# Spreading the late head pairs' index matmuls over steps 3 and 4 of the attention loop, with the code copy on ScalarE moved later

A Trainium2 kernel in raw Bass, reviewed for correctness before it was run.

## The reference

~~~python
import numpy as np
import jax
import jax.numpy as jnp
def _softmax(x, axis=-1):
    return jax.nn.softmax(x, axis=axis)
def _gelu(x):
    return jax.nn.gelu(x, approximate=True)
def _silu(x):
    return jax.nn.silu(x)
def _sigmoid(x):
    return jax.nn.sigmoid(x)
def _layernorm(x, axis=-1, eps=1e-05):
    m = jnp.mean(x, axis=axis, keepdims=True)
    v = jnp.var(x, axis=axis, keepdims=True)
    return (x - m) / jnp.sqrt(v + eps)
def _scatter_add(tgt, idx, src, axis=0):
    return tgt.at[idx].add(src)
def _segment_sum(src, seg, n):
    return jax.ops.segment_sum(src, seg, n)
kernel_name = 'mk_adaln_d1_jaxref_r8_40161d'
def setup_inputs(seed: int=0):
    np.random.seed(seed)
    _w = jnp.asarray
    def _L0_attn_setup():
        import jax, jax.numpy as jnp
        import numpy as np
        B, L, E, H = (4, 128, 128, 16)
        D = E // H
        SPARSITY = 0.4
        NEG_INF = jnp.float32(-1e+30)
        key = jax.random.key(seed)
        ks = jax.random.split(key, 8)
        s = 0.02
        return {'hidden_states': jax.random.normal(ks[0], (B, L, E), jnp.float32), 'qkv_w': jax.random.normal(ks[1], (3 * E, E), jnp.float32) * s, 'qkv_b': jax.random.normal(ks[2], (3 * E,), jnp.float32) * s, 'r_w1': jax.random.normal(ks[3], (E // 4, E), jnp.float32) * s, 'r_b1': jax.random.normal(ks[4], (E // 4,), jnp.float32) * s, 'r_w2': jax.random.normal(ks[5], (H, E // 4), jnp.float32) * s, 'r_b2': jax.random.normal(ks[6], (H,), jnp.float32) * s}
    _L0_attn_in = _L0_attn_setup()
    def _L0_ffn_setup():
        import jax, jax.numpy as jnp
        import numpy as np
        B, T, D, E = (4, 128, 128, 8)
        HD = 4 * D
        key = jax.random.key(seed)
        k1, k2, k3, k4 = jax.random.split(key, 4)
        std = 0.5 * D ** (-0.5)
        bound = 3.0 ** 0.5 * std
        x = jax.random.normal(k1, (B, T, D), dtype=jnp.float32)
        router_w = jax.random.normal(k2, (E, D), dtype=jnp.float32) * 0.02
        expert_fc = jax.random.uniform(k3, (E, D, HD), dtype=jnp.float32, minval=-bound, maxval=bound)
        expert_proj = jax.random.normal(k4, (E, D, HD), dtype=jnp.float32) * 0.02
        return {'x': x, 'router_w': router_w, 'expert_fc': expert_fc, 'expert_proj': expert_proj}
    _L0_ffn_in = _L0_ffn_setup()
    _L0_c = _w((lambda *s: np.random.randn(*s).astype(np.float32) * 0.05)(1, 128))
    _L0_wmod = _w((lambda *s: np.random.randn(*s).astype(np.float32) * 0.05)(128, 6 * 128) * 128 ** (-0.5))
    _d = {'L0_attn_hidden_states': _L0_attn_in['hidden_states'], 'L0_attn_qkv_w': _L0_attn_in['qkv_w'], 'L0_attn_qkv_b': _L0_attn_in['qkv_b'], 'L0_attn_r_w1': _L0_attn_in['r_w1'], 'L0_attn_r_b1': _L0_attn_in['r_b1'], 'L0_attn_r_w2': _L0_attn_in['r_w2'], 'L0_attn_r_b2': _L0_attn_in['r_b2'], 'L0_ffn_router_w': _L0_ffn_in['router_w'], 'L0_ffn_expert_fc': _L0_ffn_in['expert_fc'], 'L0_ffn_expert_proj': _L0_ffn_in['expert_proj'], 'L0_c': _L0_c, 'L0_wmod': _L0_wmod}
    _x0 = _d['L0_attn_hidden_states']
    _d['L0_attn_hidden_states'] = jax.random.normal(jax.random.fold_in(jax.random.key(seed), 1), (1, 2048, 128), dtype=_x0.dtype)
    del _x0
    return _d
def reference(L0_attn_hidden_states, L0_attn_qkv_w, L0_attn_qkv_b, L0_attn_r_w1, L0_attn_r_b1, L0_attn_r_w2, L0_attn_r_b2, L0_ffn_router_w, L0_ffn_expert_fc, L0_ffn_expert_proj, L0_c, L0_wmod):
    def _L0_attn_ref(hidden_states, qkv_w, qkv_b, r_w1, r_b1, r_w2, r_b2):
        import jax, jax.numpy as jnp
        import numpy as np
        B, L, E, H = (4, 128, 128, 16)
        D = E // H
        SPARSITY = 0.4
        NEG_INF = jnp.float32(-1e+30)
        bsz, tgt_len, embed_dim = hidden_states.shape
        qkv = (hidden_states @ qkv_w.T + qkv_b).reshape(bsz, tgt_len, 3, H, D)
        qkv = jnp.transpose(qkv, (2, 0, 3, 1, 4))
        q, k, v = (qkv[0], qkv[1], qkv[2])
        h1 = jax.nn.relu(hidden_states @ r_w1.T + r_b1)
        routing_logits = jax.nn.sigmoid(h1 @ r_w2.T + r_b2)
        routing_scores = jax.nn.sigmoid(routing_logits)
        attn = jnp.einsum('bhqd,bhkd->bhqk', q, k) / jnp.sqrt(jnp.float32(D))
        k_keep = max(1, int(tgt_len * SPARSITY))
        rs_t = jnp.transpose(routing_scores, (0, 2, 1))
        _, top_idx = jax.lax.top_k(rs_t, k_keep)
        keep = jnp.zeros((bsz, H, tgt_len), dtype=bool)
        keep = keep.at[jnp.arange(bsz)[:, None, None], jnp.arange(H)[None, :, None], top_idx].set(True)
        sparse = jnp.where(keep[:, :, None, :], attn, NEG_INF)
        w = jax.nn.softmax(sparse.astype(jnp.float32), axis=-1).astype(q.dtype)
        out = jnp.einsum('bhqk,bhkd->bhqd', w, v)
        out = jnp.transpose(out, (0, 2, 1, 3)).reshape(bsz, tgt_len, embed_dim)
        return out
    def _L0_ffn_ref(x, router_w, expert_fc, expert_proj):
        import jax, jax.numpy as jnp
        import numpy as np
        B, T, D, E = (4, 128, 128, 8)
        HD = 4 * D
        logits = jnp.einsum('btd,ed->bte', x, router_w)
        probs = jax.nn.softmax(logits, axis=-1)
        expert_ids = jnp.argmax(probs, axis=-1)
        mask = jax.nn.one_hot(expert_ids, E, dtype=x.dtype)
        h = jnp.einsum('btd,edh->ebth', x, expert_fc)
        h = jnp.square(jax.nn.relu(h))
        out_e = jnp.einsum('ebth,edh->ebtd', h, expert_proj)
        output = jnp.einsum('ebtd,bte->btd', out_e, mask)
        return output
    x = L0_attn_hidden_states
    mod = (_silu(L0_c) @ L0_wmod).reshape(L0_c.shape[0], 6, 1, -1)
    sa, ca, ga, sb, cb, gb = (mod[:, 0], mod[:, 1], mod[:, 2], mod[:, 3], mod[:, 4], mod[:, 5])
    ga = (2 * (ga >= 0) - 1) * jnp.maximum(jnp.abs(ga), 0.25)
    gb = (2 * (gb >= 0) - 1) * jnp.maximum(jnp.abs(gb), 0.25)
    h = _layernorm(x, axis=-1) * (1 + ca) + sa
    x = x + ga * _L0_attn_ref(h, L0_attn_qkv_w, L0_attn_qkv_b, L0_attn_r_w1, L0_attn_r_b1, L0_attn_r_w2, L0_attn_r_b2)
    h = _layernorm(x, axis=-1) * (1 + cb) + sb
    x = x + gb * _L0_ffn_ref(h, L0_ffn_router_w, L0_ffn_expert_fc, L0_ffn_expert_proj)
    return x
_drawn_inputs = setup_inputs
def setup_inputs(seed=0):
    import zlib
    import numpy as np
    out = dict(_drawn_inputs(seed))
    spreads = {}
    factors = {'L0_attn_qkv_w': 8.0,
     'L0_attn_qkv_b': 8.0,
     'L0_attn_r_w1': 8.0,
     'L0_attn_r_b1': 8.0,
     'L0_attn_r_w2': 8.0}
    for name, (base, spread) in spreads.items():
        noise = np.random.default_rng([zlib.crc32(name.encode()), seed]).standard_normal(out[name].shape)
        drawn = base * np.exp(spread * noise) if base else spread * noise
        out[name] = jnp.asarray(drawn.astype(out[name].dtype))
    for name, factor in factors.items():
        out[name] = (out[name] * factor).astype(out[name].dtype)
    return out
~~~

## The kernel before

This version passed the check below.

Parts that the change does not touch are left out, as marked.

~~~python
import itertools
from contextlib import ExitStack
import concourse.bass as bass
from concourse import mybir
P = 128
F32 = mybir.dt.float32
BF16 = mybir.dt.bfloat16
FP16 = mybir.dt.float16
I32 = mybir.dt.int32
U32 = mybir.dt.uint32
ALU = mybir.AluOpType
ACT = mybir.ActivationFunctionType
AX = mybir.AxisListType
L = 2048
E = 128
H = 16
D = E // H
KEEP = int(L * 0.4)
NT = L // P
NP = H // 2
RH = E // 4
EPS = 1e-5
REM = KEEP - 6 * P
GAP = P - REM
BLOCKS = 7
STEPS = 13
SHARED = 6
EARLY = 7
NOT_KEPT = 1023.0
PARTS = 3
KROWS = 6 * D
SROWS = KROWS + PARTS
KTCOLS = 7 * P
ROWS = 32
GROUPS = P // ROWS
CODES = GROUPS * BLOCKS
NQ = 4
CHUNK = L // NQ
NCH = NP * NQ
UPC = 16
LEAD = 28
KSTEPS = 7
RING = 3
GATHER_FROM = [0, 0, 0] + [NQ * (i - 2) + 1 for i in range(3, NP)]
TURN_AFTER = 7
ODD_AFTER, ODD_TURN_AFTER = 7, 9
AHEAD = 5
LIST_BESIDE = {NQ * (i - 3) + 3: i for i in range(AHEAD, NP)}
# ... lines 49 to 57 left out
ORDER = unit_order()
NU = len(ORDER)
LAST = [max(u for u in range(NU) if ORDER[u][0] == n) for n in range(NCH)]
def ring_table():
    ring = [("unit", u) for u in range(LEAD)]
    for n in range(NCH):
        for j in range(UPC):
            if j == TURN_AFTER and n % NQ == 1 and n // NQ + 1 < NP:
                ring.append(("turn", n // NQ + 1))
            if LEAD + UPC * n + j < NU:
                ring.append(("unit", LEAD + UPC * n + j))
    return ring
RING_USE = ring_table()
RING_AT = {use: pos for pos, use in enumerate(RING_USE)}
NE = 8
HD = 4 * E
SLOT_TILES = NT + NE - 1
FETCH = 8
RSQRT_FROM = float(0x5f3759df)
NOBODY = float(1 << 20)
OFFSET = (1 << 23) // P
ROUNDS = 11
CHUNKS = 8
CT = L // CHUNKS
# ... lines 82 to 123 left out
def build(nc, x, w_q, w_kv, b_q, b_kv, w_r1, b_r1, w_r2, b_r2, c_col, wmod, w_route, w_fc, w_proj, const, out):
    _, at = constants()
    NCONST = const.shape[1]
    q_parts_dram = nc.dram_tensor("q_parts_dram", (H, PARTS, D, L), BF16, kind="Internal").ap()
    kv_dram = nc.dram_tensor("kv_dram", (L * H, 2 * D), F32, kind="Internal").ap()
    rows_dram = nc.dram_tensor("rows_dram", (L, 2 * E), F32, kind="Internal").ap()
    with ExitStack() as ctx:
        def sb(name, shape, dt=F32):
            return ctx.enter_context(nc.sbuf_tensor(name, shape, dt))
        def ps(name, shape, dt=F32):
            return ctx.enter_context(nc.psum_tensor(name, shape, dt))
        def sem(name):
            return ctx.enter_context(nc.semaphore(name))
        X = sb("X", [P, NT, E])
        C = sb("C", [P, NCONST])
        WQ = sb("WQ", [P, E])
        WKV = sb("WKV", [P, 2 * E])
# ... lines 141 to 143 left out
        WMOD = sb("WMOD", [P, 6 * E])
        BQ = sb("BQ", [P, 1])
        BG = sb("BG", [P, NP, STEPS, 2 * D])
# ... lines 147 to 162 left out
        XN = sb("XN", [P, NT, E])
        HT = sb("HT", [P, SLOT_TILES * P])
# ... lines 165 to 167 left out
        QP = sb("QP", [P, PARTS, L], BF16)
        WE = sb("WE", [P, NE, 2 * HD])
        KV = sb("KV", [P, NT, 2 * E])
# ... lines 171 to 185 left out
        ABUF = sb("ABUF", [P, 2112])
# ... lines 187 to 193 left out
        G = sb("G", [P, 2, STEPS, 2 * D])
        KR = sb("KR", [P, 2, 2, STEPS, D])
        KS = sb("KS", [P, 2, STEPS, 64], BF16)
        RS = sb("RS", [P, 2, P], BF16)
        VS = sb("VS", [P, 2, STEPS, 32])
        KT = sb("KT", [P, 2, KTCOLS], BF16)
        QS = sb("QS", [P, 2, L], BF16)
# ... lines 201 to 203 left out
        NM = sb("NM", [P, 2, PARTS, 4])
        NMB = NM[:, :, :, :].rearrange("p e a t -> p (e a t)").bitcast(BF16)
        MT = sb("MT", [2 * PARTS * 4, 2, P], BF16)
        PR = sb("PR", [P, KSTEPS, 1024])
# ... lines 208 to 212 left out
        OS = sb("OS", [P, 512])
        SUMS = sb("SUMS", [P, P])
        OTS = sb("OTS", [P, 2, NT, 32])
        REC = sb("REC", [P, 2, NT, 2])
        AT = XN
# ... lines 218 to 222 left out
        WROUTE = sb("WROUTE", [P, NE])
        lowerb = sb("lowerb", [P, P], BF16)
        onesb = sb("onesb", [P, P], BF16)
        LM = sb("LM", [P, 4, NT])
        LE = sb("LE", [P, 6, P])
        OHB = sb("OHB", [P, NE * NT], BF16)
        CUM = sb("CUM", [P, 1 + NE * NT])
        EN = sb("EN", [P, 6, NE])
        SLB = sb("SLB", [P, NE, NT])
        SLC = sb("SLC", [P, NE, NT])
# ... lines 233 to 242 left out
        TE = sb("TE", [P, SLOT_TILES, NE])
        TEF = sb("TEF", [P, SLOT_TILES])
        TEI = sb("TEI", [P, SLOT_TILES + 1], I32)
        X2 = X[:, :, :]
        XN2 = ABUF[:, 0:NT * E].rearrange("p (t e) -> p t e", e=E)
        GAT = KV[:, :, 0:E]
        HS = KV[:, :, :]
        at_lane = QS[:, 0, :].bitcast(FP16).rearrange("p (t q) -> p t q", q=P)
        H2T = AT[:, :, :].rearrange("p t e -> p (t e)")
        YS = flat[:, 0:SLOT_TILES * P].rearrange("p (t e) -> p t e", e=E)
        WB = flat[:, 3072:5120].rearrange("p (b c) -> p b c", b=2)
        RELU = flat[:, 5120:7168].rearrange("p (k c) -> p k c", k=2)
        RL, R2 = RELU[:, 0, :].rearrange("p (a c) -> p a c", a=2), RELU[:, 1, :].rearrange("p (a c) -> p a c", a=2)
        WFC, WPROJ = WB[:, :, 0:HD], WB[:, :, HD:]
        ST = ps("ST", [P, 2, 1024])
        SC = ps("SC", [P, RING, 512])
        OP = ps("OP", [P, 512])
        MP, MI = SC[:, 1, :], SC[:, 2, :]
# ... lines 261 to 342 left out
        q_done = sem("q_done")
        idx_mm = sem("idx_mm")
        columns_late = sem("columns_late")
        rows_copied = sem("rows_copied")
# ... lines 347 to 353 left out
        sum_done = sem("sum_done")
        sum_copied = sem("sum_copied")
        otr_done = sem("otr_done")
        o_copied = sem("o_copied")
# ... lines 358 to 407 left out
        def _(sp):
# ... lines 409 to 444 left out
            for n in range(NCH):
                if n % NQ == 0 and 1 <= n // NQ < NP - 1:
                    sp.wait_ge(st_filled, KSTEPS * n)
                    load_q(n // NQ + 1)
# ... lines 449 to 459 left out
        def _(pool):
# ... lines 461 to 500 left out
            pool.wait_ge(bias_in, 16)
            def gathers(i, tiles=range(STEPS), fetched=gathered):
                pool.wait_ge(idx_ready, i + 1)
                if i >= 2:
                    pool.wait_ge(v_ready, i)
                    pool.wait_ge(o_norm, 2 * (i - 2))
                for s in tiles:
                    if i >= 2:
                        pool.wait_ge(exp_done, KSTEPS * GATHER_FROM[i] + 2 * s + 1)
# ... lines 510 to 567 left out
            def columns(i):
                done = 3 * (i - AHEAD)
                pool.wait_ge(idx_mm, i - AHEAD + 1)
                pool.wait_ge(v_ready, i - 1)
                by_code_of = B1[:, i % AHEAD].rearrange("p t e c -> p (t e) c")
# ... lines 573 to 637 left out
        def _(act):
# ... lines 639 to 666 left out
            for part in range(PARTS):
                for g in range(4):
                    act.wait_ge(q_done, 4 * part + g + 1)
                    nc.scalar.activation(QP[:, part, 512 * g:512 * g + 512],
                                         ST[:, g // 2, 512 * (g % 2):512 * (g % 2) + 512],
                                         ACT.Identity, bias=BQ[:, 0:1]).then_inc(q_ready, 1)
            def copy_codes(i):
                act.wait_ge(idx_mm, i + 1)
                if i >= 2:
                    act.wait_ge(row_mm, i - 1)
                nc.scalar.activation(by_code[:, i % 2, :], tokens_of(i)[0], ACT.Copy).then_inc(code_copied, 1)
            def copy_rows(i):
                act.wait_ge(row_mm, i + 1)
                if i > AHEAD:
                    act.wait_ge(idx_ready, i)
                nc.scalar.activation(rows16[:, :], tokens_of(i)[1], ACT.Copy, scale=float(H)).then_inc(rows_copied, 1)
            for i in range(AHEAD):
                copy_codes(i)
            act.wait_ge(ktr_odd, 1)
            nc.scalar.activation(KT[64:128, 0, :], OP[:, :].bitcast(BF16)[64:128, 0:KTCOLS], ACT.Copy)\
                .then_inc(kt_odd, 1)
            def copy_mt(n):
                act.wait_ge(mtr_done, n + 1)
                if n >= 2:
                    act.wait_ge(mrow, 32 * (n - 1))
                nc.scalar.activation(MT[:, n % 2, :], turned_m(n), ACT.Copy).then_inc(mt_ready, 1)
            def copy_kt(i):
                act.wait_ge(ktr_done, i)
                nc.scalar.activation(KT[:, i % 2, :], bank16(RING_AT["turn", i])[:, 0:KTCOLS], ACT.Copy)\
                    .then_inc(kt_ready, 1)
            def copy_o(n):
                act.wait_ge(pv_done, 4 * (n + 1))
                if n >= 1:
                    act.wait_ge(sum_done, n)
                nc.scalar.activation(OS[:, :], OP[:, :], ACT.Copy).then_inc(o_copied, 1)
            def copy_sum(n):
                act.wait_ge(sum_done, n + 1)
                if n >= 1:
                    act.wait_ge(otr_done, n)
                nc.scalar.activation(SUMS[:, :], summed(n), ACT.Copy).then_inc(sum_copied, 1)
            def copy_ot(n):
                i, c = n // NQ, n % NQ
                act.wait_ge(otr_done, n + 1)
                if i >= 2:
                    act.wait_ge(o_norm, 2 * (i - 1))
                nc.scalar.activation(OTS[:, i % 2, 4 * c:4 * c + 4, :].rearrange("p t c -> p (t c)"), turned_o(n),
                                     ACT.Copy).then_inc(ot_ready, 1)
            def weights(n, k, weighed):
                act.wait_ge(st_filled, KSTEPS * n + k + 1)
                if n >= 1:
                    act.wait_ge(pv_done, 4 * (n - 1) + weighed)
                cols = 512 if k == 3 else 1024
                nc.scalar.activation(PR[:, k, 0:cols], ST[:, (KSTEPS * n + k) % 2, 0:cols], ACT.Exp,
                                     scale=float(D) ** -0.5).then_inc(exp_done, 1)
            copy_mt(0)
            act.wait_ge(mt_ready, 1)
            act.dma_start(QS[64 + KROWS:64 + SROWS, 0, 0:CHUNK].rearrange("a (t q) -> a t q", q=P), MT[12:24, 0, :])\
                .then_inc(mrow, 16)
            for n in range(NCH):
                weights(n, 0, 1)
                weights(n, 1, 1)
                if n >= 1:
                    copy_o(n - 1)
                weights(n, 2, 3)
                if n >= 1:
                    copy_sum(n - 1)
                if n % NQ == 1 and n // NQ + 1 < NP:
                    copy_kt(n // NQ + 1)
                weights(n, 3, 2)
                if n >= 1:
                    act.wait_ge(otr_done, n)
                if n + 1 < NCH:
                    copy_mt(n + 1)
                if n >= 1:
                    copy_ot(n - 1)
                if n in LIST_BESIDE:
                    copy_codes(LIST_BESIDE[n])
                if n - 1 in LIST_BESIDE:
                    copy_rows(LIST_BESIDE[n - 1])
                weights(n, 4, 3)
                weights(n, 5, 4)
                weights(n, 6, 4)
            copy_o(NCH - 1)
            copy_sum(NCH - 1)
            copy_ot(NCH - 1)
            def turned2(g):
                act.wait_ge(xt2_done, g + 1)
                nc.scalar.activation(H2T[:, 512 * g:512 * g + 512], turned_rows2(g),
                                     ACT.Identity, bias=mod_col[:, 3:4], scale=one_cb[:, 0:1])\
                    .then_inc(h2_ready, 1)
            act.wait_ge(warm, 2)
            nc.scalar.activation(warmed[:, 0:1], eps[:, 0:1], ACT.Sqrt).then_inc(warm, 1)
            act.wait_ge(h2_ready, 2)
            turned2(2)
            act.wait_ge(stats2_ready, 32)
            nc.scalar.activation(std[:, 12:16], mv[:, 12:16, 1], ACT.Sqrt, bias=eps[:, 0:1]).then_inc(std2_ready, 1)
            act.wait_ge(warm, 3)
            nc.scalar.activation(warmed[:, 0:1], ccol[:, :], ACT.Exp).then_inc(warm, 1)
            turned2(3)
            act.wait_ge(tail_dve, 2)
            nc.scalar.activation(LE[:, 1, :], LE[:, 0, :], ACT.Exp).then_inc(exp2_done, 1)
            def turned_rows(n):
                act.wait_ge(hst_done, n + 1)
                nc.scalar.activation(HT[:, P * n:P * n + P], ST[:, n % 2, 512:512 + P],
                                     ACT.Identity, bias=mod_col[:, 3:4], scale=one_cb[:, 0:1])\
                    .then_inc(hst_ready, 1)
            def squared_relu(n):
                b = n % 2
                act.wait_ge(up_done, n + 1)
                if n >= 2:
                    act.wait_ge(down_done, n - 1)
                nc.scalar.activation(RL[:, b, :], SC[:, b, :], ACT.Relu).then_inc(relu_done, 1)
                act.wait_ge(relu_done, n + 1)
                nc.scalar.activation(R2[:, b, :], RL[:, b, :], ACT.Square).then_inc(sq_done, 1)
            turned_rows(0)
            turned_rows(1)
            for n in range(SLOT_TILES):
                squared_relu(n)
                if n + 2 < SLOT_TILES:
                    turned_rows(n + 2)
        @block.vector
        def _(dve):
            v = nc.vector
            next_step = itertools.count(1).__next__
            v.memset(ones[:, :], 1.0).then_inc(dve_step, 1)
            dve.wait_ge(dve_step, next_step())
            v.memset(eps[:, :], EPS).then_inc(dve_step, 1)
            dve.wait_ge(dve_step, next_step())
            for r in (32, 96):
                v.memset(QS[r:r + 32, :, :].bitcast(F32), 0.0).then_inc(qs_zero, 1)
            def statistics(g):
                dve.wait_ge(x_in[g], 16)
                for t in range(4 * g, 4 * g + 4):
                    v.bn_stats(stats[:, t, :], X[:, t, :]).then_inc(stats_ready, 1)
                for t in range(4 * g, 4 * g + 4):
                    dve.wait_ge(stats_ready, 8 * g + t - 4 * g + 1)
                    v.bn_aggr(mv[:, t, :], stats[:, t, :]).then_inc(stats_ready, 1)
            def normalize1(g):
                dve.wait_ge(std_ready, g + 1)
                v.reciprocal(rstd[:, 4 * g:4 * g + 4], std[:, 4 * g:4 * g + 4]).then_inc(dve_step, 1)
                dve.wait_ge(dve_step, next_step())
                for t in range(4 * g, 4 * g + 4):
                    v.tensor_scalar(XN[:, t, :], X[:, t, :], mv[:, t, 0:1], rstd[:, t:t + 1], ALU.subtract,
                                    ALU.mult).then_inc(xn_ready, 1)
            statistics(0)
            statistics(1)
            dve.wait_ge(silu_ready, 1)
# ... lines 814 to 872 left out
            T = candidate[:, ROUNDS, 0:1]
# ... lines 874 to 926 left out
            def onehot(i):
                if i >= 2:
                    dve.wait_ge(idx_mm, i - 1)
                shape = [P, 2, ROWS, NT]
                v.tensor_tensor(A1[:, i % 2, :, :, :], place16[:, :, :].rearrange("p q (a t) -> p a q t", a=1).to_broadcast(shape),
# ... lines 932 to 944 left out
            index(AHEAD - 1)
            def prep(tiles, count, landed, first, done):
                dve.wait_ge(landed, 16 * count)
                def rep(ap, n):
                    return ap.rearrange("p s (a d) -> p s a d", a=1).to_broadcast([P, count, n, D])
                def stack(c, n):
                    return KS[:, 0, tiles, D * c:D * (c + n)].rearrange("p s (a d) -> p s a d", a=n)
                k, k1, k2 = G[:, 0, tiles, 0:D], KR[:, 0, 0, tiles, :], KR[:, 0, 1, tiles, :]
                v.tensor_tensor(G[:, 0, tiles, :], G[:, 0, tiles, :], BG[:, 0, tiles, :], ALU.add).then_inc(k_first, 1)
                dve.wait_ge(k_first, first + 1)
                v.tensor_copy(stack(0, 3), rep(k, 3)).then_inc(k_first, 1)
                dve.wait_ge(k_first, first + 2)
                v.tensor_tensor(k1, k, KS[:, 0, tiles, 0:D], ALU.subtract).then_inc(k_first, 1)
                dve.wait_ge(k_first, first + 3)
                v.tensor_copy(stack(3, 2), rep(k1, 2)).then_inc(k_first, 1)
                dve.wait_ge(k_first, first + 4)
                v.tensor_tensor(k2, k1, KS[:, 0, tiles, 3 * D:4 * D], ALU.subtract).then_inc(k_first, 1)
                dve.wait_ge(k_first, first + 5)
                v.tensor_copy(stack(5, 1), rep(k2, 1)).then_inc(done, 1)
# ... lines 964 to 1014 left out
            for n in range(NCH):
                first = LEAD + UPC * n
                units(min(first, NU), min(first + 3, NU))
                if n in LIST_BESIDE:
                    onehot(LIST_BESIDE[n])
                units(min(first + 3, NU), min(first + 10, NU))
                if n % NQ == 1 and n >= NQ:
                    reciprocal(n // NQ - 1)
                units(min(first + 10, NU), min(first + UPC, NU))
# ... lines 1024 to 1102 left out
            LG = SC[:, 2, 0:NT * NE]
# ... lines 1104 to 1126 left out
            RANK = OP[:, 0:P]
            OWNER = OP[:, 2 * P:2 * P + SLOT_TILES]
# ... lines 1129 to 1224 left out
                if n >= 2:
                    result(n - 2)
            for n in range(SLOT_TILES - 2, SLOT_TILES):
                result(n)
        @block.tensor
        def _(pe):
            mm = nc.tensor.matmul
            pe.wait_ge(const_in, 16)
            pe.wait_ge(silu_ready, 2)
            for c in range(6):
                last = mm(OP[:, c:c + 1], WMOD[:, P * c:P * c + P], silu[:, :], start=True, stop=True)
            for a, c in ((0, 2), (1, 5)):
                last = mm(OP[:, P + P * a:2 * P + P * a], silu_b[:, :], WMOD[:, P * c:P * c + P], start=True, stop=True)
            last.then_inc(mod_done, 1)
            for g in range(4):
                for t in range(4 * g, 4 * g + 4):
                    pe.wait_ge(xn_ready, t + 1)
                    last = nc.tensor.transpose(ST[:, g // 2, 512 * (g % 2) + P * (t % 4):512 * (g % 2) + P * (t % 4) + P],
                                               XN[:, t, :], ident)
                last.then_inc(xt_done, 1)
            pe.wait_ge(w_in, 16 * 8)
            for j in range(4):
                pe.wait_ge(ht_ready, j + 1)
                last = mm(SC[32 * j:32 * j + RH, 0, :], WR1[:, :], HT[:, 512 * j:512 * j + 512], start=True, stop=True)
            last.then_inc(h1_done, 1)
            pe.wait_ge(wr2_in, 8)
            pe.wait_ge(h1_ready, 1)
            mm(SC[:, 1, 0:CT], WR2[:, 0, :], H1[:, 0:CT], start=True, stop=False)
            mm(SC[:, 1, 0:CT], WR2[:, 1, :], H1[:, CT:2 * CT], start=False, stop=True).then_inc(logit_done, 1)
            pe.wait_ge(gate_ready, 1)
            def kv(n):
                if n >= 2:
                    pe.wait_ge(kv_ready, n - 1)
                to = [OP[:, :], MI][n % 2]
                for t in range(2):
                    last = mm(to[:, 2 * E * t:2 * E * t + 2 * E], HT[:, P * (2 * n + t):P * (2 * n + t) + P], WKV[:, :],
                              start=True, stop=True)
                last.then_inc(kv_done, 1)
            def q_chunk(g):
                mm(ST[:, g // 2, 512 * (g % 2):512 * (g % 2) + 512], WQ[:, :], HT[:, 512 * g:512 * g + 512],
                   start=True, stop=True).then_inc(q_done, 1)
            def q_rest(part, g):
                pe.wait_ge(q_ready, 4 * (part - 1) + g + 1)
                mm(ST[:, g // 2, 512 * (g % 2):512 * (g % 2) + 512], minusb[:, :], QP[:, part - 1, 512 * g:512 * g + 512],
                   start=False, stop=True, skip_group_check=True).then_inc(q_done, 1)
            pe.wait_ge(score0, 2)
            pe.wait_ge(init_dve, 2)
            for r in range(ROUNDS):
                pe.wait_ge(search_dve, 3 * (r + 1))
                mm(SC[:, r % 2, 0:3], same_head16[:, :], counts[:, r, :], start=True, stop=True).then_inc(search_pe, 1)
                if r < 8:
                    kv(r)
                else:
                    q_chunk(r - 8)
            pe.wait_ge(sel_pe, 2)
            mm(MP[:, 0:2], before, totals[:, :], start=True, stop=True)
            mm(MP[:, 2:4], same_head, totals[:, :], start=True, stop=True).then_inc(pos_done, 1)
            q_chunk(3)
            for g in range(4):
                q_rest(1, g)
            pe.wait_ge(pos_ready, 1)
            for u in range(2):
                last = nc.tensor.transpose(MP[:, P * u:P * u + P], W5[:, P * u:P * u + P], ident)
            last.then_inc(pos_done, 1)
            for g in range(4):
                q_rest(2, g)
            def index_mm(i):
                if i < AHEAD:
                    pe.wait_ge(columns_ready, i + 1)
                else:
                    pe.wait_ge(columns_late, 3 * (i - AHEAD + 1))
                pe.wait_ge(onehot_ready, i + 1)
                if i >= 2:
                    pe.wait_ge(code_copied, i - 1)
                for t in range(NT):
                    last = mm(tokens_of(i)[0], B1[:, i % AHEAD, t, :, :].rearrange("p e c -> p (e c)"), A1[:, i % 2, :, :, t],
                              start=(t == 0), stop=(t == NT - 1), skip_group_check=True)
                last.then_inc(idx_mm, 1)
            def row_to_partition(i):
                pe.wait_ge(code_copied, i + 1)
                if 2 <= i < AHEAD:
                    pe.wait_ge(idx_ready, i - 1)
                to_row = cc("to_row").rearrange("p (e w s) -> p e w s", e=2, w=GROUPS)
                for w in range(GROUPS):
                    for e in range(2):
                        last = mm(tokens_of(i)[1][ROWS * w:ROWS * (w + 1), :], by_code[:, i % 2, ROWS * e:ROWS * (e + 1)],
                                  to_row[0:2 * CODES, e, w, :], start=(e == 0), stop=(e == 1))
                last.then_inc(row_mm, 1)
            pe.wait_ge(kv_ready, NT // 2)
            pe.wait_ge(q_ready, 4 * PARTS)
            for i in range(AHEAD):
                index_mm(i)
                row_to_partition(i)
            def ring(use):
                pos = RING_AT[use]
                if pos < RING:
                    pe.wait_ge(idx_ready, AHEAD)
                    pe.wait_ge(kt_even, 1)
                    return bank(pos)
                kind, number = RING_USE[pos - RING]
                if kind == "turn":
                    pe.wait_ge(kt_ready, number)
                else:
                    pe.wait_ge(s_reduced, number + 1)
                return bank(pos)
            def score_unit(u):
                n, qt, f, e = ORDER[u]
                i, c = n // NQ, n % NQ
                if c == 0 and i >= 1 and ORDER[u - 1][0] == n - 1:
                    pe.wait_ge([qs_even, qs_odd][i % 2], 96 * (i // 2 + 1))
                    pe.wait_ge(kt_ready, i)
                to = ring(("unit", u))
                rows = slice(64 * e, 64 * e + KROWS)
                q = QS[rows, i % 2, CHUNK * c + P * qt:CHUNK * c + P * (qt + 1)]
                if f == 0:
                    last = mm(to[:, 0:410], q, KT[rows, i % 2, 0:410], start=True, stop=True)
                elif e == 0:
                    last = mm(to[:, 0:409], q, KT[rows, i % 2, 410:KEEP], start=True, stop=True)
                else:
                    mm(to[:, 0:358], q, KT[rows, i % 2, 410:768], start=True, stop=True)
                    last = mm(to[:, 358:409], q, KT[rows, i % 2, 768 + GAP:KTCOLS], start=True, stop=True)
                last.then_inc(s_filled, 1)
            def turn_k(i):
                to = bank16(RING_AT["turn", i])
                pe.wait_ge(prep_ready, i)
                ring(("turn", i))
                for k in range(6):
                    nc.tensor.transpose(to[:, P * k:P * k + P], KS[:, i % 2, 2 * k:2 * k + 2, :].rearrange("p s c -> p (s c)"),
                                        identb[:, :])
                nc.tensor.transpose(to[:, 6 * P:7 * P], RS[:, i % 2, :], identb[:, :]).then_inc(ktr_done, 1)
            def turn_m(n):
                pe.wait_ge(m_split, n + 1)
                nc.tensor.transpose(turned_m(n), NMB[:, 1::2], identb[:, :]).then_inc(mtr_done, 1)
            def sum_groups(n):
                pe.wait_ge(o_copied, n + 1)
                if n + 1 < NCH:
                    pe.wait_ge(exp_done, KSTEPS * (n + 1) + 2)
                for t in range(4):
                    last = mm(summed(n)[32 * t:32 * t + 32, :], cc("sum_groups"), OS[:, P * t:P * t + P],
                              start=True, stop=True)
                last.then_inc(sum_done, 1)
            def turn_o(n):
                pe.wait_ge(sum_copied, n + 1)
                nc.tensor.transpose(turned_o(n), SUMS[:, :], ident).then_inc(otr_done, 1)
            def scores(n, k, e, first):
                i, c = n // NQ, n % NQ
                at_step = KSTEPS * n + k
                if first:
                    if at_step >= 2:
                        pe.wait_ge(exp_done, at_step - 1)
                    if k == 5 and n >= 1:
                        pe.wait_ge(ot_ready, n)
                    if k == 5 and n in LIST_BESIDE:
                        pe.wait_ge(code_copied, LIST_BESIDE[n] + 1)
                    if k == 5 and n - 1 in LIST_BESIDE:
                        pe.wait_ge(rows_copied, LIST_BESIDE[n - 1] - AHEAD + 1)
                    if k == 5 and n + 1 < NCH:
                        pe.wait_ge(mt_ready, n + 2)
                    if n == 0 and k == 1:
                        pe.wait_ge(mt_ready, 1)
                rows = slice(0, 64 + SROWS) if k == 3 else slice(64 * e, 64 * e + SROWS)
# ... lines 1386 to 1393 left out
                if first:
                    pe.wait_ge(v_ready, i + 1)
                    if n >= 1:
                        pe.wait_ge(o_copied, n)
                for g in range(4):
                    k, e = steps_[g // 2], g % 2
                    tile = 2 * (k - (k > 3)) + e
                    last = mm(OP[32 * g:32 * g + 32, :], VS[:, i % 2, tile, :], PR[:, k, 512 * e:512 * e + 512],
                              start=first, stop=False, skip_group_check=True)
                last.then_inc(pv_done, 1)
            def weigh_shared(n):
                i = n // NQ
                pe.wait_ge(exp_done, KSTEPS * n + 4)
                for g in range(4):
                    last = mm(OP[32 * g:32 * g + 32, P * g:P * g + P], VS[:, i % 2, 12, :], PR[:, 3, P * g:P * g + P],
                              start=False, stop=False, skip_group_check=True)
                last.then_inc(pv_done, 1)
            pe.wait_ge(prepared0, 1)
            for k in range(6):
                nc.tensor.transpose(SC[0:64, 1, :].bitcast(BF16)[:, P * k:P * k + P], KS[:, 0, 2 * k, :], identb[:, :])
            nc.tensor.transpose(SC[0:64, 1, :].bitcast(BF16)[:, 6 * P:7 * P], RS[:, 0, 0:64], identb[:, :])\
                .then_inc(ktr_even, 1)
            pe.wait_ge(kt_even, 1)
            pe.wait_ge(qs_even, 96)
            for u in range(ODD_TURN_AFTER):
                score_unit(u)
            pe.wait_ge(prepared0, 2)
            for k in range(6):
                nc.tensor.transpose(OP[64:128, :].bitcast(BF16)[:, P * k:P * k + P], KS[:, 0, 2 * k + 1, :], identb[:, :])
            nc.tensor.transpose(OP[64:128, :].bitcast(BF16)[:, 6 * P:7 * P], RS[:, 0, 64:128], identb[:, :])\
                .then_inc(ktr_odd, 1)
            for u in range(ODD_TURN_AFTER, 12):
                score_unit(u)
            pe.wait_ge(kt_odd, 1)
            for u in range(12, LAST[0] + 3):
                score_unit(u)
            pe.wait_ge(q_ready, 4 * PARTS)
            turn_m(0)
            for u in range(LAST[0] + 3, LEAD):
                score_unit(u)
            def keep_busy(times):
                for _ in range(times):
                    mm(SC[:, 0, :], identb[:, :], QP[:, 0, 0:512], start=True, stop=True)
            def turn_rows2(g):
                if g >= 2:
                    pe.wait_ge(exp_done, KSTEPS * NCH)
                for t in range(4):
                    pe.wait_ge(xn2_ready, 4 * g + t + 1)
                    last = nc.tensor.transpose(turned_rows2(g)[:, P * t:P * t + P], XN2[:, 4 * g + t, 0:E], ident)
                last.then_inc(xt2_done, 1)
            def route(g):
                pe.wait_ge(h2_ready, g + 1)
                for t in range(4 * g, 4 * g + 4):
                    last = mm(SC[:, 2, NE * t:NE * t + NE], H2T[:, P * t:P * t + P], WROUTE[:, :], start=True, stop=True)
                last.then_inc(route_done, 1)
            for n in range(NCH):
                units = [u for u in range(LEAD + UPC * n, LEAD + UPC * n + UPC) if u < NU]
                def unit():
                    if units:
                        score_unit(units.pop(0))
                pe.wait_ge(mrow, 32 * (n + 1))
                for k in range(KSTEPS):
                    e = 1 - ORDER[units[0]][3] if units else 0
                    if k == 3:
                        scores(n, k, 0, True)
                        unit()
                        unit()
                        if n in LIST_BESIDE:
                            pe.wait_ge(sum_copied, n)
                            index_mm(LIST_BESIDE[n])
                        if n - 1 in LIST_BESIDE:
                            pe.wait_ge(sum_copied, n)
                            row_to_partition(LIST_BESIDE[n - 1])
                        continue
                    scores(n, k, e, True)
                    unit()
                    if k == 4:
                        if n >= 1:
                            turn_o(n - 1)
                        if n + 1 < NCH:
                            turn_m(n + 1)
                    scores(n, k, 1 - e, False)
                    unit()
                    if k == 1:
                        if n >= 1:
                            weigh(n - 1, (5, 6))
                        unit()
                    if k == 2 and n % NQ == 1 and n // NQ + 1 < NP:
                        turn_k(n // NQ + 1)
                    if k == 2 and n >= 1:
                        sum_groups(n - 1)
                    if k == 4:
                        weigh(n, (0, 1), first=True)
                        unit()
                    if k == 5:
                        weigh_shared(n)
                        if n == NCH - 1:
                            pe.wait_ge(s_reduced, NU)
                            turn_rows2(0)
                            turn_rows2(1)
                weigh(n, (2, 4))
                unit()
                assert not units
            weigh(NCH - 1, (5, 6))
            route(0)
            sum_groups(NCH - 1)
            route(1)
            turn_o(NCH - 1)
            keep_busy(4)
            turn_rows2(2)
            route(2)
            keep_busy(6)
            turn_rows2(3)
            route(3)
            keep_busy(14)
            pe.wait_ge(oh_ready, 1)
            mm(OP[:, 0:P], lowerb[:, :], OHB[:, :], start=True, stop=True)
            mm(OP[:, P:2 * P], onesb[:, :], OHB[:, :], start=True, stop=True).then_inc(rank_done, 1)
            keep_busy(10)
            for t in range(NT):
                pe.wait_ge(lanes_ready, 2 + t // 8)
                last = mm(OP[:, 2 * P:2 * P + SLOT_TILES], at_lane[:, t, :], in_tile[:, 1, t, :], start=(t == 0), stop=(t == NT - 1))
            last.then_inc(owner_done, 1)
            def turn_rows(n):
                pe.wait_ge(fetched[n % FETCH], 16 * (n // FETCH + 1))
                if n >= 2:
                    pe.wait_ge(hst_ready, n - 1)
                nc.tensor.transpose(ST[:, n % 2, 512:512 + P], HS[:, n % NT, 0:E], ident).then_inc(hst_done, 1)
            def up(n):
                b = n % 2
                pe.wait_ge(fc_ready, n + 1)
                pe.wait_ge(hst_ready, n + 1)
                if n >= 2:
                    pe.wait_ge(relu_done, n - 1)
                for c in range(4):
                    last = mm(SC[:, b, P * c:P * c + P], WFC[:, b, P * c:P * c + P], HT[:, P * n:P * n + P],
                              start=True, stop=True)
                last.then_inc(up_done, 1)
            def down(n):
                b = n % 2
                pe.wait_ge(proj_ready, n + 1)
                pe.wait_ge(sq_done, n + 1)
                if n >= 2:
                    pe.wait_ge(y_gated, n - 1)
                for c in range(4):
                    last = mm(ST[:, b, 0:E], R2[:, b, P * c:P * c + P], WPROJ[:, b, P * c:P * c + P],
                              start=(c == 0), stop=(c == 3))
                last.then_inc(down_done, 1)
            keep_busy(16)
            turn_rows(0)
# ... lines 1544 to 1559 left out
def kernel(**inputs):
# ... lines 1561 to 1567 left out
    arrays = {
# ... lines 1569 to 1574 left out
        "b_r1": np.tile(g["L0_attn_r_b1"], 4).reshape(P, 1),
        "w_r2": np.tile(g["L0_attn_r_w2"].T, (4, 1)),
        "b_r2": np.tile(g["L0_attn_r_b2"], CHUNKS).reshape(P, 1),
# ... lines 1578 to 1587 left out
    args = [nc.dram_tensor(k, a.shape, mybir.dt.from_np(a.dtype), kind="ExternalInput").ap() for k, a in arrays.items()]
    args.append(nc.dram_tensor("out_0", (1, L, E), F32, kind="ExternalOutput").ap())
# ... lines 1590 to 1593 left out
~~~

## The change

For head pairs 5 to 7, the token-index list is built beside the attention loop by sixteen accumulating one-hot matmuls. The change cuts that burst into four parts of four and places them between score units and score matmuls of steps 3 and 4. TensorE then feeds the vector and scalar engines more evenly instead of pausing both behind one block. The ScalarE copy of the finished codes moves behind the step-4 exponentials, so ScalarE does not wait early for the last part.

~~~diff
--- before.py
+++ after.py
@@ -738,13 +738,13 @@
                 if n + 1 < NCH:
                     copy_mt(n + 1)
                 if n >= 1:
                     copy_ot(n - 1)
-                if n in LIST_BESIDE:
-                    copy_codes(LIST_BESIDE[n])
                 if n - 1 in LIST_BESIDE:
                     copy_rows(LIST_BESIDE[n - 1])
                 weights(n, 4, 3)
+                if n in LIST_BESIDE:
+                    copy_codes(LIST_BESIDE[n])
                 weights(n, 5, 4)
                 weights(n, 6, 4)
             copy_o(NCH - 1)
             copy_sum(NCH - 1)
@@ -1287,20 +1287,25 @@
                 last = nc.tensor.transpose(MP[:, P * u:P * u + P], W5[:, P * u:P * u + P], ident)
             last.then_inc(pos_done, 1)
             for g in range(4):
                 q_rest(2, g)
-            def index_mm(i):
+            def index_ready(i):
                 if i < AHEAD:
                     pe.wait_ge(columns_ready, i + 1)
                 else:
                     pe.wait_ge(columns_late, 3 * (i - AHEAD + 1))
                 pe.wait_ge(onehot_ready, i + 1)
                 if i >= 2:
                     pe.wait_ge(code_copied, i - 1)
-                for t in range(NT):
+            def index_mm(i):
+                index_ready(i)
+                index_part(i, range(NT))
+            def index_part(i, tiles):
+                for t in tiles:
                     last = mm(tokens_of(i)[0], B1[:, i % AHEAD, t, :, :].rearrange("p e c -> p (e c)"), A1[:, i % 2, :, :, t],
                               start=(t == 0), stop=(t == NT - 1), skip_group_check=True)
-                last.then_inc(idx_mm, 1)
+                if NT - 1 in tiles:
+                    last.then_inc(idx_mm, 1)
             def row_to_partition(i):
                 pe.wait_ge(code_copied, i + 1)
                 if 2 <= i < AHEAD:
                     pe.wait_ge(idx_ready, i - 1)
@@ -1456,25 +1461,32 @@
                     e = 1 - ORDER[units[0]][3] if units else 0
                     if k == 3:
                         scores(n, k, 0, True)
                         unit()
+                        if n in LIST_BESIDE:
+                            pe.wait_ge(sum_copied, n)
+                            index_ready(LIST_BESIDE[n])
+                            index_part(LIST_BESIDE[n], range(0, 4))
                         unit()
                         if n in LIST_BESIDE:
-                            pe.wait_ge(sum_copied, n)
-                            index_mm(LIST_BESIDE[n])
+                            index_part(LIST_BESIDE[n], range(4, 8))
                         if n - 1 in LIST_BESIDE:
                             pe.wait_ge(sum_copied, n)
                             row_to_partition(LIST_BESIDE[n - 1])
                         continue
                     scores(n, k, e, True)
                     unit()
+                    if k == 4 and n in LIST_BESIDE:
+                        index_part(LIST_BESIDE[n], range(8, 12))
                     if k == 4:
                         if n >= 1:
                             turn_o(n - 1)
                         if n + 1 < NCH:
                             turn_m(n + 1)
                     scores(n, k, 1 - e, False)
                     unit()
+                    if k == 4 and n in LIST_BESIDE:
+                        index_part(LIST_BESIDE[n], range(12, NT))
                     if k == 1:
                         if n >= 1:
                             weigh(n - 1, (5, 6))
                         unit()
~~~

## The check

The check is the build for the chip, then a run in the instruction-level simulator with its race detector on. The run must end, and the outputs must be finite and agree with the reference within bounds. The ways it can end:

A. it passes
B. a data race: two accesses to the same memory (SBUF, PSUM or DRAM) that nothing orders, a PSUM bank conflict among them
C. a semaphore race: a wait that different increments can meet, or an increment or clear that is not ordered with a wait and can change what the wait sees
D. deadlock or hang: instructions wait on each other for ever, whether the build finds the cycle, the simulator stops, or the run times out
E. NaN or inf turns up in an output or on the way
F. wrong values: finite, but they differ from the reference by more than the check allows
G. a read of memory that was never written or still holds another tile's data, or an access out of bounds
H. the build refuses the kernel: no space, an operand or instruction that the hardware rules do not allow, or a check of the builder such as low-precision accumulation
I. the chip stops the program with an error

## The review, before the run

**Where the accumulator lives.** `tokens_of` is not shown, but the waits locate it.
- `ST`, `SC` and `OP` fill all eight PSUM banks.
- `OP` is excluded. `weigh(n, (0, 1), first=True)` writes it at k = 4 without waiting for `code_copied`.
- Step 3 uses `cols = 512` of `ST[:, (7n+3)%2]`, so columns 512:1024 of that buffer are spare until step 5, which has the same parity.
- Exactly at `k == 5` the scores wait for `ot_ready`, `code_copied`, `rows_copied` and `mt_ready`.
- The other half cannot hold the turned tiles. At k = 4 the PE has only waited for exp through step 2, so step 3's scores are still live there.

So `summed`, `turned_o`, `turned_m` and the late `tokens_of(i)[0]` share one 2 KiB bank, `ST[:, (n+1)%2, 512:1024]`.

**The discipline before the change.** The bank ran in phases:
1. `sum_groups` writes, then ACT copies the sums.
2. PE waits `sum_copied` and writes index, rows, `turn_o` and `turn_m`.
3. ACT copies everything out after `otr_done` and `mtr_done`.

`turn_m(n + 1)` was PE's last write to the bank before step 5.

**Least trusted place: `index_part(..., range(12, NT))`.** `LIST_BESIDE` is {11: 5, 15: 6, 19: 7}. At n = 11 the PE order is now parts 0–3, unit, 4–7, half of the step-4 scores, unit, 8–11, `turn_o(10)`, `turn_m(12)`, the other half of the scores, unit, 12–15.

ACT leaves `weights(11, 3, 2)`, waits `otr_done` and `mtr_done`, and runs `copy_mt(12)` and `copy_ot(10)`. Both read this bank. `copy_ot` reads all 128 partitions.

PE meanwhile writes the 56×64 result of tiles 12–15 there. Between `turn_m` and that part PE waits only for a unit's `s_reduced`, which comes from VectorE. The waits for `ot_ready` and `mt_ready` come later, at k = 5.

Nothing orders the ACT reads against the PE writes. The columns differ, but the Trainium skill's PSUM page makes a bank × quadrant the unit of collision, whatever the address.

Timing does not clearly separate them. After `turn_m`, PE has roughly 0.4 µs of scores and a unit, while two ACT copies of 128 columns take roughly 0.5 µs. The same pattern recurs at n = 15 and 19.

**Second fault, same bank.** `turn_o` and `turn_m` now run inside an open accumulation group. By the same page, a 2-byte transpose, or any matmul that starts a group, clears the written-bits of the whole bank on the quadrants it writes. `turn_o` covers all four quadrants.

Tile 12 has `start=False`, meets cleared bits and overwrites. Tiles 0–11 are lost, so the token lists of pairs 5–7 would be wrong but finite. `skip_group_check=True` silences the group check on these matmuls. This shows only in the final comparison, after the unordered access at trip 11.

**Checked and found safe.**
- `idx_mm`: `NT - 1 in tiles` is true only for the last part, so there is one increment per pair as before.
- Early pairs: `index_mm` still calls `index_ready` and all sixteen tiles.
- Deadlock: `copy_codes` follows `weights(n, 4, 3)`, whose `st_filled` PE raises before the last part. PE waits for that copy's `code_copied` no earlier than k = 5. No cycle appears.
- `index_ready` comes one unit earlier, after eight units of the trip. VectorE's `onehot` needs only the first three reduced.
- `row_to_partition` at n = 12, 16, 20 comes after the codes of the previous trip. Those trips have no index parts.
- `A1` and `B1` reuse still hangs on `idx_mm`, raised by the last matmul.
- Reads of the code tile by `copy_codes`: ordered by `idx_mm`. Step 5's overwrite is ordered by `code_copied`.
- Shapes, dtypes and space are unchanged.

Chances: A 4%, B 59%, C 1%, D 2%, E 1%, F 30%, G 1%, H 2%, I 0%.

Forecast: B

## The result

The version failed with a data race.

~~~text
PsumBankConflict: PSUM bank conflict (core 0): Activation READ(ST) and the earlier PE WRITE(ST) both use PSUM bank 1, partitions 0-31, and nothing orders them: the earlier instruction is PE instruction #909 and engine Activation is only synchronized with PE instructions through #902. Two engines may not access one 2048-byte PSUM bank within the same 32-partition quadrant at the same time, reads included and whether or not their bytes overlap (here partitions 0-55 on PE and 0-23 on Activation): the bank is one single-ported RAM per partition and the hardware does not arbitrate. On trn2 the NEFF runs to completion and NRT reports TRAINIUM_NC_ERROR_TYPE_PSUM_COLLISION (NRT_EXEC_COMPLETED_WITH_ERR, code 1004), a colliding read can return corrupted data and a colliding Activation or DVE write is mostly dropped; measured for every pairing of a PE write, an Activation read or write and a DVE read or write in one block, clean across quadrants and across banks. Order the two with a semaphore wait, or put them on different banks. (neuron-cc's scheduler fences such pairs, in a pass concourse does not run; Tile serializes the accesses to each PSUM bank.)
Prior Instruction I-6370 :  PE Matmult out=[dt.float32@ST_set+832:[[2048, 56], [1, 64]]] in=[dt.float16@ABUF_set+1039:[[4224, 128], [16, 64]], dt.float16@B1_set+840:[[4480, 128], [1, 56]]] start_tensor_calc=False stop_tensor_calc=True tile_size=(128, 64) tile_position=(0, 0)  update:S[idx_mm]++1
Current Instruction I-1634 : ACT Activation wait:S[mrow]>=352 out=[dt.bfloat16@MT_set:[[256, 24], [1, 128]]] in=[dt.bfloat16@ST_set+1024:[[4096, 24], [1, 128]], 0, 1, 0] func=ActivationFunctionType.Copy  update:S[mt_ready]++1
~~~

## The repair

A later version passed the same check. Against the failing version:

~~~diff
--- before.py
+++ after.py
@@ -733,23 +733,23 @@
                 if n % NQ == 1 and n // NQ + 1 < NP:
                     copy_kt(n // NQ + 1)
                 weights(n, 3, 2)
                 if n >= 1:
                     act.wait_ge(otr_done, n)
                 if n + 1 < NCH:
                     copy_mt(n + 1)
                 if n >= 1:
                     copy_ot(n - 1)
+                if n in LIST_BESIDE:
+                    copy_codes(LIST_BESIDE[n])
                 if n - 1 in LIST_BESIDE:
                     copy_rows(LIST_BESIDE[n - 1])
                 weights(n, 4, 3)
-                if n in LIST_BESIDE:
-                    copy_codes(LIST_BESIDE[n])
                 weights(n, 5, 4)
                 weights(n, 6, 4)
             copy_o(NCH - 1)
             copy_sum(NCH - 1)
             copy_ot(NCH - 1)
             def turned2(g):
                 act.wait_ge(xt2_done, g + 1)
                 nc.scalar.activation(H2T[:, 512 * g:512 * g + 512], turned_rows2(g),
                                      ACT.Identity, bias=mod_col[:, 3:4], scale=one_cb[:, 0:1])\
@@ -1459,39 +1459,39 @@
                 pe.wait_ge(mrow, 32 * (n + 1))
                 for k in range(KSTEPS):
                     e = 1 - ORDER[units[0]][3] if units else 0
                     if k == 3:
                         scores(n, k, 0, True)
                         unit()
                         if n in LIST_BESIDE:
                             pe.wait_ge(sum_copied, n)
                             index_ready(LIST_BESIDE[n])
-                            index_part(LIST_BESIDE[n], range(0, 4))
+                            index_part(LIST_BESIDE[n], range(0, 5))
                         unit()
                         if n in LIST_BESIDE:
-                            index_part(LIST_BESIDE[n], range(4, 8))
+                            index_part(LIST_BESIDE[n], range(5, 10))
                         if n - 1 in LIST_BESIDE:
                             pe.wait_ge(sum_copied, n)
                             row_to_partition(LIST_BESIDE[n - 1])
                         continue
                     scores(n, k, e, True)
+                    if k == 4 and n in LIST_BESIDE:
+                        index_part(LIST_BESIDE[n], range(10, 13))
                     unit()
                     if k == 4 and n in LIST_BESIDE:
-                        index_part(LIST_BESIDE[n], range(8, 12))
+                        index_part(LIST_BESIDE[n], range(13, NT))
                     if k == 4:
                         if n >= 1:
                             turn_o(n - 1)
                         if n + 1 < NCH:
                             turn_m(n + 1)
                     scores(n, k, 1 - e, False)
                     unit()
-                    if k == 4 and n in LIST_BESIDE:
-                        index_part(LIST_BESIDE[n], range(12, NT))
                     if k == 1:
                         if n >= 1:
                             weigh(n - 1, (5, 6))
                         unit()
                     if k == 2 and n % NQ == 1 and n // NQ + 1 < NP:
                         turn_k(n // NQ + 1)
                     if k == 2 and n >= 1:
                         sum_groups(n - 1)
                     if k == 4:
~~~

## Which parts matter

Each of these was run through the same check:

- only the part of the repair at lines 1487 to 1488 (from `if k == 4 and n in LIST_BESIDE:`) of the failing version: deadlocked ("DeadlockException: Deadlock detected! / simulate(): machine quiescent with 14 timeline(s) still parked — deadlock: /   core 0 I-150: parked on SemWait { wait: SyncWait { sync_type: semaphore, id: 114, ant_name: Some("st_filled"), wait_mode: sem_ge_imm, wait_value: Some(84), wait_reg: None }, receive_overhead_ns: 0 }")
- the repair without its part at lines 742 to 742 (from `if n - 1 in LIST_BESIDE:`) of the failing version: deadlocked ("DeadlockException: Deadlock detected! / simulate(): machine quiescent with 14 timeline(s) still parked — deadlock: /   core 0 I-150: parked on SemWait { wait: SyncWait { sync_type: semaphore, id: 114, ant_name: Some("st_filled"), wait_mode: sem_ge_imm, wait_value: Some(84), wait_reg: None }, receive_overhead_ns: 0 }")
- the repair without its part at lines 745 to 746 (from `if n in LIST_BESIDE:`) of the failing version: failed with a data race ("RaceCondition: Single-core race (core 0) / WRITE(by_code) without proper synchronization with prior op WRITE(by_code) which is Activation instruction #174, but this WRITE is only synchronized with Activation instructions through #170. / Prior Instruction I-1640 : ACT Activation wait:S[row_mm]>=4 out=[dt.float32@by_code_set+64:[[128, 56], [1, 64]]] in=[dt.float32@ST_set+832:[[2048, 56], [1, 64]], 0, 1, 0] func=ActivationFunctionType.Copy  update:S[code_copied]++1")
- the repair without its part at lines 1468 to 1471 (from `index_part(LIST_BESIDE[n], range(0, 4))`) of the failing version: gave wrong values ("output 0 (1, 2048, 128): relative error 1.749e-01 (under 2e-2 is asked for); farthest at (0, 764, 88): 5.3378167152404785 for 1.7795052528381348")
- the repair without its part at lines 1477 to 1479 (from `unit()`) of the failing version: deadlocked ("DeadlockException: Deadlock detected! / simulate(): machine quiescent with 14 timeline(s) still parked — deadlock: /   core 0 I-150: parked on SemWait { wait: SyncWait { sync_type: semaphore, id: 114, ant_name: Some("st_filled"), wait_mode: sem_ge_imm, wait_value: Some(84), wait_reg: None }, receive_overhead_ns: 0 }")
- only the part of the repair at lines 742 to 742 (from `if n - 1 in LIST_BESIDE:`) of the failing version: failed with a data race, as before

## Why

**Where the two accesses sit.** `LIST_BESIDE` evaluates to {11: 5, 15: 6, 19: 7}. The message belongs to trip 11.
- `copy_mt(n)` waits `mrow` for 32 * (n - 1). The printed wait is 352, so this is `copy_mt(12)`, which ACT calls in trip 11. It reads bf16 element 1024 of `ST`, which is byte 2048, the start of bank 1.
- The prior matmul carries `update:S[idx_mm]++1`, so it is the last index matmul, tile 15 of pair 5. It writes fp32 column 832, byte 3328, also in bank 1.

The bytes are disjoint. The conflict is bank 1, partitions 0-31: PE writes partitions 0-55 and ACT reads 0-23.

**Why nothing orders them.** In step 4 the failing PE order was tiles 8–11, `turn_o(10)`, `turn_m(12)`, the other half of the scores, a unit, then tiles 12–15. `copy_mt(12)` waits `act.wait_ge(mtr_done, n + 1)`, which `turn_m(12)` raises. ACT is therefore ordered after `turn_m(12)` and nothing later.

The numbers fit. If #902 is `turn_m(12)` and #909 is tile 15, the four index matmuls are #906 to #909. That leaves three for the half score step and the unit. The body of `scores` is partly left out, so the three are inferred.

In this trip the printed code makes PE wait for `mt_ready` and `ot_ready` only at `k == 5`, which comes after this part. The version before issued all sixteen tiles at k = 3, ahead of both transposes.

**What the repair does.** Tiles 10–12 now come before the first step-4 unit. Tiles 13–15 come after it, and both come before `turn_o(n - 1)` and `turn_m(n + 1)`. The late `range(12, NT)` part is gone. PE matmuls complete in program order, so the existing `otr_done` and `mtr_done` waits now cover tile 15. At the front, `sum_copied` already holds the first part behind `copy_sum`. This is a cure, not a silenced check. It also closes the accumulation group before either transpose writes the bank.

**What the runs of parts say.**
- Two variants never issue tile 15: the removal at 1487–1488 alone, and the repair without 1477–1479. In code order, ACT reaches `copy_codes(5)` in trip 11 and needs `idx_mm` at 6. PE has passed its place for tile 15 and reaches step 5, where it needs `code_copied` at 6. ACT waits for an increment that no instruction makes, and PE waits for ACT. The printed `st_filled` 84 is 7 × 12, which matches SP's `KSTEPS * n` wait at n = 12, a victim.
- Without line 742 there is no `copy_codes(5)` at all, so PE parks on the same `code_copied` wait.
- Without 745–746 the copy runs twice, and the second write of `by_code` races with the first.
- Without 1468–1471 the parts are 0–3, 4–7, 10–12 and 13–15. Tiles 8 and 9 are missing, hence the wrong values.
- Line 742 alone still fails with a data race, reported as before without its message.

So the cure is the placement of the tiles ahead of the transposes. The ranges at 1468–1471 keep the sixteen tiles complete.

**Not settled.** The move of `copy_codes` back was never left out as a whole; each half was left out alone. By the code it has nothing to do with this race, because a late copy still follows `idx_mm` and precedes the k = 5 wait. A smaller repair by the code would be to change `range(8, 12)` to `range(8, NT)` in place and drop the late part (not run).

No run shows whether the transposes inside the open group would also have given wrong values in the failing version, since it stopped at the conflict.

## On a chip

Yes, if the two accesses overlap in time: the Trainium skill's PSUM page reports that a TensorE write and a ScalarE read in one bank and quadrant raise `PSUM_COLLISION`, and that colliding reads return mostly wrong data. Here that would damage `MT`, or the turned sums read by `copy_ot`. Whether they overlap on a given chip run is a matter of timing that nothing shown settles.

## The review in hindsight

The review named the bank, the trip, the `range(12, NT)` part and the ACT reads that were not ordered with it, and chose B. The deciding step was to list every wait PE meets after `turn_m`: "Between `turn_m` and that part PE waits only for a unit's `s_reduced`, which comes from VectorE."

Two points were weaker. The timing estimate let ACT start its copies as soon as `turn_m` ended. The message has the last index matmul as the earlier access, ahead of the read by `copy_mt(12)`. The verdict did not depend on that.

The second fault was put as certain: "Tiles 0–11 are lost". For all 56 partitions that rests on `turn_o` clearing the written-bits on both quadrants of the result. The 2-byte transpose `turn_m` writes only 24 partitions, so by the page it clears one quadrant, and the start flag of `turn_o`'s fp32 transpose is not printed. No run confirms the loss.

## What to carry to other kernels

When a burst of matmuls is split and its pieces are moved past other writers of the same PSUM bank, find for every reader of that bank which matmul its wait covers; a piece placed after that matmul is unordered with the read unless PE first waits for the reader, even when its columns differ. Place all pieces before the instruction whose semaphore the reader already waits on, or make PE wait for the reader before the late piece, and check that the first piece still waits for the earlier readers of the bank. The pieces must still add up to the whole range: in the runs above a missing last tile deadlocked the kernel, and missing middle tiles gave wrong values. Keep group starts and 2-byte transposes that write the same quadrants of the bank out of an open accumulation group as well, since a group start or a 2-byte transpose clears the bank's written-bits on its quadrants.
